# A change to a kernel

A Trainium2 kernel in Tile for eight cores. Each change is traced through the code before it is run; then its result is given, and at the end why.

## The inputs

From the reference program:

~~~python
kernel_name = 'mk_macaron_d1_jaxref_r4_378460'
~~~

The reference program's inputs, by name, type and shape, before any split over the cores:

~~~text
L0_attn_x: bfloat16 [8, 1024, 256]
L0_attn_W_attn: bfloat16 [768, 256]
L0_attn_b_attn: bfloat16 [768]
L0_attn_W_proj: bfloat16 [256, 256]
L0_attn_b_proj: bfloat16 [256]
L0_attn_rel_emb: bfloat16 [32, 16]
L0_ffn_in_proj_w: bfloat16 [768, 256]
L0_ffn_in_proj_b: bfloat16 [768]
L0_ffn_out_proj_w: bfloat16 [256, 256]
L0_ffn_out_proj_b: bfloat16 [256]
L0_ffn_ln1_g: bfloat16 [256]
L0_ffn_ln1_b: bfloat16 [256]
L0_ffn_ln2_g: bfloat16 [256]
L0_ffn_ln2_b: bfloat16 [256]
L0_ffn_wg: bfloat16 [256, 8]
L0_ffn_w1: bfloat16 [8, 256, 1024]
L0_ffn_b1: bfloat16 [8, 1024]
L0_ffn_w2: bfloat16 [8, 1024, 256]
L0_ffn_b2: bfloat16 [8, 256]
~~~

## The kernel

This version passes the check below.

~~~python
import math
import ml_dtypes
import numpy as np
import concourse.bass as bass
import concourse.tile as tile
from concourse import mybir
F32 = mybir.dt.float32
BF = mybir.dt.bfloat16
ACT = mybir.ActivationFunctionType
ALU = mybir.AluOpType
AX = mybir.AxisListType
NCH = 8
LN_EPS = 1e-5
CAP = 1024.0
LIMIT = 72.0
def input_shard_spec():
    ax = ("core_a", "core_b", "hbm")
    return {
        "L0_ffn_w1": (ax, None, None),
        "L0_ffn_b1": (ax, None),
        "L0_ffn_w2": (ax, None, None),
        "L0_ffn_b2": (ax, None),
    }
def _bf_consts():
    p = np.arange(128)
    l, i = p // 16, p % 16
    ident = np.eye(128)
    m1 = (l[:, None] == l[None, :]) & (i[:, None] < i[None, :])
    sel = l[:, None] == np.arange(8)[None, :]
    l64 = np.arange(128) % 8
    rows = (np.arange(128) < 64)[:, None]
    la = (l64[:, None] == l[None, :]) & rows
    lb = (l64[:, None] < l[None, :]) & rows
    k = np.arange(256) % 32
    mask = np.where((p[:, None] % 32) // 8 == k[None, :] // 8, 0.0, -30000.0)
    bones = (p[:, None] // 32 == np.arange(4)[None, :]) & (p[:, None] % 32 < 16)
    return np.concatenate([ident, m1, sel, la, lb, ident[::-1], mask, bones], axis=1).astype(ml_dtypes.bfloat16)
def _lc_table():
    l = np.arange(128) // 16
    r = np.arange(64)
    out = np.zeros((8, 64, 128))
    for c in range(8):
        out[c] = ((r % 8)[:, None] == l[None, :]) & ((r // 8) < c)[:, None]
    return out.astype(ml_dtypes.bfloat16)
def _f_consts():
    return np.broadcast_to(np.arange(8.0), (128, 8)).astype(np.float32)
def _t5_consts():
    t = np.arange(384)
    delta = t - 127
    rp = np.maximum(delta, 0).astype(np.int32)
    with np.errstate(divide="ignore"):
        lg = np.log(rp.astype(np.float32) / np.float32(16) + np.float32(1e-10)).astype(np.float32)
    large = 16 + (lg / np.float32(math.log(8)) * np.float32(16)).astype(np.int32)
    large = np.minimum(large, 31)
    bucket = np.where(rp < 16, rp, large)
    oh = (bucket[None, :] == np.arange(32)[:, None]).astype(np.float32)
    valid = np.broadcast_to((delta >= 0).astype(np.float32), (32, 384))
    return np.concatenate([oh, valid], axis=1).astype(ml_dtypes.bfloat16)
def kernel(tc, ins, outs):
    nc = tc.nc
    out = outs[0]
    with (
        tc.tile_pool(name="const", bufs=1) as cst,
        tc.tile_pool(name="big", bufs=1) as big,
        tc.tile_pool(name="work", bufs=2) as wk,
        tc.tile_pool(name="small", bufs=2) as sm,
        tc.tile_pool(name="dram", bufs=1, space=bass.MemoryType.DRAM) as dram,
        tc.tile_pool(name="ps2", bufs=2, space=bass.MemoryType.PSUM) as ps2,
        tc.tile_pool(name="ps1", bufs=3, space=bass.MemoryType.PSUM) as ps1,
        tc.tile_pool(name="psa", bufs=1, space=bass.MemoryType.PSUM) as psa,
    ):
        _body(tc, nc, ins, out, cst, big, wk, sm, dram, ps2, ps1, psa)
def _body(tc, nc, ins, out, cst, big, wk, sm, dram, ps2, ps1, psa):
    pid = nc.partition_id()
    nc.scalar.preload_act_table_set("natural_log_exp_and_others")
    x = ins["L0_attn_x"]
    def mm(dtype=F32):
        if dtype == F32:
            return ps1.tile([128, 512], F32, tag="mm", name="mm")
        return ps1.tile([128, 1024], BF, tag="mm", name="mmb")
    def sc2(name):
        return ps2.tile([128, 2, 512], F32, tag="sc", name=name)
    xall = big.tile([128, NCH, 256], BF, name="xall", tag="xall")
    xv = x[:, :, :].rearrange("l (j c i) d -> l c i j d", j=8, c=8)
    for l in range(8):
        eng = nc.sync if l % 2 == 0 else nc.scalar
        eng.dma_start(
            out=xall[16 * l : 16 * l + 16, :, :],
            in_=xv[l, bass.ds(pid, 1), :, :, :].rearrange("o i j d -> (o i) j d"),
        )
    cb = cst.tile([128, 908], BF, name="cb")
    nc.sync.dma_start(out=cb[:], in_=nc.inline_tensor(_bf_consts(), name="cbt")[:, :])
    ident = cb[:, 0:128]
    m1 = cb[:, 128:256]
    sel = cb[:, 256:264]
    la = cb[0:64, 264:392]
    lb = cb[0:64, 392:520]
    flip = cb[:, 520:648]
    maskt = cb[:, 648:904]
    bones = cb[:, 904:908]
    wnat = big.tile([128, 16, 256], BF, name="wnat", tag="s8a")
    nc.scalar.dma_start(out=wnat[:, 0:6, :], in_=ins["L0_ffn_in_proj_w"][:, :].rearrange("(m p) d -> p m d", p=128))
    nc.sync.dma_start(out=wnat[:, 6:8, :], in_=ins["L0_ffn_out_proj_w"][:, :].rearrange("(m p) d -> p m d", p=128))
    w12 = big.tile([128, 4096], BF, name="w12", tag="s8b")
    w1n = w12[:, 0:2048].rearrange("p (k f) -> p k f", k=2)
    w2n = w12[:, 2048:4096].rearrange("p (m d) -> p m d", m=8)
    nc.sync.dma_start(out=w1n, in_=ins["L0_ffn_w1"][0, :, :].rearrange("(k p) f -> p k f", p=128))
    nc.sync.dma_start(out=w2n, in_=ins["L0_ffn_w2"][0, :, :].rearrange("(m p) d -> p m d", p=128))
    iota8 = cst.tile([128, 8], F32, name="iota8")
    nc.sync.dma_start(out=iota8[:], in_=nc.inline_tensor(_f_consts(), name="cft")[:, :])
    lc = cst.tile([64, 128], BF, name="lc")
    lct = nc.inline_tensor(_lc_table(), name="lct")
    nc.sync.dma_start(out=lc[:], in_=lct[bass.ds(pid, 1), :, :].rearrange("o p f -> (o p) f"))
    nc.sync.dma_start(out=wnat[:, 8:14, :], in_=ins["L0_attn_W_attn"][:, :].rearrange("(m p) d -> p m d", p=128))
    nc.sync.dma_start(out=wnat[:, 14:16, :], in_=ins["L0_attn_W_proj"][:, :].rearrange("(m p) d -> p m d", p=128))
    t5 = cst.tile([32, 768], BF, name="t5")
    nc.sync.dma_start(out=t5[:], in_=nc.inline_tensor(_t5_consts(), name="t5t")[:, :])
    def colvec(ap, m, name):
        raw = cst.tile([128, m], BF, name=name + "_b")
        with nc.allow_non_contiguous_dma("bias vector"):
            nc.gpsimd.dma_start(out=raw[:], in_=ap.rearrange("(m p) -> p m", p=128))
        return raw
    def rowbc(ap, name, n=128):
        raw = cst.tile([n, 256], BF, name=name)
        nc.gpsimd.dma_start(out=raw[:], in_=ap.rearrange("(o d) -> o d", o=1).to_broadcast([n, 256]))
        return raw
    ipb_b = colvec(ins["L0_ffn_in_proj_b"][:], 6, "ipb")
    obbr = rowbc(ins["L0_ffn_out_proj_b"][:], "obbr", 1)
    g1_b = colvec(ins["L0_ffn_ln1_g"][:], 2, "g1")
    b1ln_c = colvec(ins["L0_ffn_ln1_b"][:], 2, "b1ln")
    wg_b = cst.tile([128, 2, 8], BF, name="wg_b")
    nc.gpsimd.dma_start(out=wg_b[:], in_=ins["L0_ffn_wg"][:, :].rearrange("(k p) e -> p k e", p=128))
    fb1_b = colvec(ins["L0_ffn_b1"][0, :], 8, "fb1")
    fb2 = cst.tile([1, 256], BF, name="fb2")
    nc.gpsimd.dma_start(out=fb2[:], in_=ins["L0_ffn_b2"][:, :])
    g1bc = rowbc(ins["L0_ffn_ln1_g"][:], "g1bc")
    b1bc = rowbc(ins["L0_ffn_ln1_b"][:], "b1bc")
    g2bc = rowbc(ins["L0_ffn_ln2_g"][:], "g2bc")
    b2bc = rowbc(ins["L0_ffn_ln2_b"][:], "b2bc")
    abv_b = colvec(ins["L0_attn_b_attn"][512:768], 2, "abv")
    pbbc = rowbc(ins["L0_attn_b_proj"][:], "pbbc")
    emb = cst.tile([32, 16], BF, name="emb")
    nc.gpsimd.dma_start(out=emb[:], in_=ins["L0_attn_rel_emb"][:, :])
    embT = cst.tile([128, 32], BF, name="embT")
    onec = cst.tile([128, 1], BF, name="onec")
    nc.vector.memset(onec[:], 1.0)
    qb_b = cst.tile([128, 4], BF, name="qb_b")
    nc.gpsimd.memset(qb_b[:], 0.0)
    with nc.allow_non_contiguous_dma("bias vector"):
        for j in range(NCH):
            nc.sync.dma_start(out=embT[16 * j : 16 * j + 16, :], in_=ins["L0_attn_rel_emb"][:, :].rearrange("b h -> h b"))
        bv = ins["L0_attn_b_attn"][0:256].rearrange("(g r d) -> r d g", g=4, r=4)
        for r in range(4):
            nc.gpsimd.dma_start(out=qb_b[32 * r : 32 * r + 16, :], in_=bv[r])
    ipb = cst.tile([128, 2], F32, name="ipb")
    g1c = cst.tile([128, 2], F32, name="g1c")
    qb = cst.tile([128, 4], F32, name="qb")
    g2h, b2h = g2bc, b2bc
    wgs = cst.tile([128, 2, 8], BF, name="wgs")
    nc.gpsimd.tensor_copy(ipb[:], ipb_b[:, 0:2])
    nc.gpsimd.tensor_copy(g1c[:], g1_b[:])
    for k in range(2):
        nc.gpsimd.tensor_scalar(wgs[:, k, :], wg_b[:, k, :], g1c[:, k : k + 1], None, ALU.mult)
    nc.gpsimd.tensor_copy(qb[:], qb_b[:])
    nc.gpsimd.tensor_scalar(g2h[:], g2bc[:], 0.5, None, ALU.mult)
    nc.gpsimd.tensor_scalar(b2h[:], b2bc[:], 0.5, None, ALU.mult)
    eps = cst.tile([128, 1], F32, name="eps")
    nc.vector.memset(eps[:], LN_EPS)
    ones = cst.tile([1, 128], BF, name="ones")
    nc.vector.memset(ones[:], 1.0)
    obr = cst.tile([1, 256], BF, name="obr")
    pbb = cst.tile([128, 256], F32, name="pbb")
    def ln_stats(src, mv, j):
        st = sm.tile([128, 6], F32, tag="bst", name="bst", bufs=4)
        nc.vector.bn_stats(st[:], src)
        nc.vector.bn_aggr(mv[:, j, :], st[:])
    def ln_rstd(mv, n, name, nmr=False):
        lnv = sm.tile([128, n], F32, tag="lnv%d" % n, name="lnv", bufs=3)
        rs = sm.tile([128, n], F32, tag="rs%s%d" % (name, n), name="rs", bufs=3)
        nc.scalar.activation(lnv[:], mv[:, 0:n, 1], ACT.Ln, bias=eps[:])
        nc.scalar.activation(rs[:], lnv[:], ACT.Exp, scale=-0.5)
        if not nmr:
            return rs
        nm = sm.tile([128, n], F32, tag="nm%s%d" % (name, n), name="nm", bufs=3)
        nc.vector.scalar_tensor_tensor(nm[:], mv[:, 0:n, 0], -1.0, rs[:], ALU.mult, ALU.mult)
        return rs, nm
    def evac(eng, dst, src):
        if eng == "v":
            nc.vector.tensor_copy(dst, src)
        else:
            nc.scalar.copy(dst, src)
    ipT = big.tile([128, 2, 768], BF, name="ipT")
    owT = big.tile([128, 2, 256], BF, name="owT")
    waqk = big.tile([128, 2, 2, 16, 32], BF, name="waqk")
    waV = big.tile([128, 2, 256], BF, name="waV")
    wpT = big.tile([128, 2, 256], BF, name="wpT")
    w1T = big.tile([128, 8, 256], BF, name="w1T", tag="s4")
    def transpose_to(dst_list, src_list):
        pt = mm(BF)
        for n, s in enumerate(src_list):
            nc.tensor.transpose(pt[:, 128 * n : 128 * n + 128], s, ident)
        for eng, dst, a, b, rr in dst_list:
            src = pt[:, 128 * a : 128 * b]
            if rr:
                src = src.rearrange(rr[0], **rr[1])
            evac(eng, dst, src)
    def prep_inproj():
        for k in range(2):
            transpose_to(
                [("v" if k else "s", ipT[:, k, :], 0, 6, None)],
                [wnat[:, m, 128 * k : 128 * k + 128] for m in range(6)],
            )
    def prep_outproj():
        transpose_to(
            [("v", owT[:].rearrange("p k d -> p (k d)"), 0, 4, None)],
            [wnat[:, 6 + m, 128 * k : 128 * k + 128] for k in range(2) for m in range(2)],
        )
        ps = mm()
        for k in range(2):
            nc.tensor.matmul(ps[0:1, 0:256], lhsT=ipb_b[:, 4 + k : 5 + k], rhs=owT[:, k, :], start=(k == 0), stop=(k == 1))
        nc.vector.tensor_tensor(obr[:], ps[0:1, 0:256], obbr[:], ALU.add)
    G = [list(range(8))]
    payload = big.tile([128, 2, 256], BF, name="payload", tag="kT")
    brow = big.tile([1, 256], BF, name="brow")
    wall = big.tile([128, 8, 512], BF, name="wall")
    ball = big.tile([8, 256], BF, name="ball")
    cnts = [big.tile([8, 64], BF, name="cnt%d" % f) for f in range(2)]
    cntg = [big.tile([64, 64], BF, name="cntg%d" % f) for f in range(2)]
    xs = [big.tile([128, 2, 256], BF, name="xs%d" % j, tag="xs%d" % j) for j in range(4)]
    xr = [big.tile([128, 2, 256], BF, name="xr%d" % j) for j in range(4)]
    ysn = [big.tile([128, 2, 256], BF, name="ys%d" % j) for j in range(4)]
    yr = [big.tile([128, 2, 256], BF, name="yr%d" % j) for j in range(4)]
    fing = [big.tile([128, 8, 256], BF, name="fing%d" % j) for j in range(NCH)]
    wgb = cst.tile([128, 8], F32, name="wgb")
    def prep_gate():
        ps = mm()
        for k in range(2):
            nc.tensor.matmul(ps[:, 0:8], lhsT=b1ln_c[:, k : k + 1].to_broadcast([128, 128]), rhs=wg_b[:, k, :], start=(k == 0), stop=(k == 1))
        nc.vector.tensor_copy(wgb[:], ps[:, 0:8])
    def prep_expert(cc, sem):
        for q in range(2):
            transpose_to(
                [("s" if q else "v", w1T[:, 4 * q : 4 * q + 4, :].rearrange("p m d -> p (m d)"), 0, 8, None)],
                [w1n[:, k, 128 * (4 * q + m) : 128 * (4 * q + m) + 128] for m in range(4) for k in range(2)],
            )
            yield
        wraw = big.tile([128, 2, 256], BF, name="wraw", tag="ue")
        for db in range(2):
            ps = mm()
            for m in range(8):
                nc.tensor.matmul(ps[:, 0:256], lhsT=w1T[:, m, 128 * db : 128 * db + 128], rhs=w2n[:, m, :], start=(m == 0), stop=(m == 7))
            nc.vector.tensor_scalar(payload[:, db, :], ps[:, 0:256], g1c[:, db : db + 1], None, ALU.mult)
            nc.scalar.copy(wraw[:, db, :], ps[:, 0:256])
            yield
        ps = mm()
        for k in range(2):
            nc.tensor.matmul(ps[0:1, 0:256], lhsT=b1ln_c[:, k : k + 1], rhs=wraw[:, k, :], start=(k == 0), stop=False)
        for m in range(8):
            nc.tensor.matmul(ps[0:1, 0:256], lhsT=fb1_b[:, m : m + 1], rhs=w2n[:, m, :], start=False, stop=(m == 7))
        nc.vector.tensor_tensor(brow[:], ps[0:1, 0:256], fb2[:], ALU.add)
        cc.remote_dma_broadcast_einops(wall[:], payload[:].rearrange("p k d -> p (k d)"), remote_sem=sem, repeat="R p f -> S p R f")
        n = 16
        n += cc.remote_dma_broadcast_einops(ball[:], brow[:], remote_sem=sem, repeat="R p f -> S (R p) f")
        cc.wait_inc(sem, n, acquire=[wall[:], ball[:]])
        yield
    def prep_attn():
        nc.gpsimd.memset(waqk[:], 0.0)
        for s in range(2):
            transpose_to(
                [
                    ("v" if m else "s", waqk[:, s, k, 8 * m : 8 * m + 8, 0:16], 2 * k + m, 2 * k + m + 1, ("p (h d) -> p h d", dict(h=8)))
                    for k in range(2)
                    for m in range(2)
                ],
                [wnat[:, 8 + 2 * s + m, 128 * k : 128 * k + 128] for k in range(2) for m in range(2)],
            )
            yield
        transpose_to(
            [("v", waV[:].rearrange("p k d -> p (k d)"), 0, 4, None), ("s", wpT[:].rearrange("p k d -> p (k d)"), 4, 8, None)],
            [wnat[:, 12 + 2 * w + m, 128 * k : 128 * k + 128] for w in range(2) for k in range(2) for m in range(2)],
        )
        yield
        ps = mm()
        for k in range(2):
            nc.tensor.matmul(ps[:, 0:256], lhsT=abv_b[:, k : k + 1].to_broadcast([128, 128]), rhs=wpT[:, k, :], start=(k == 0), stop=(k == 1))
        nc.vector.tensor_tensor(pbb[:], ps[:, 0:256], pbbc[:], ALU.add)
        yield
    etab = big.tile([128, 16, 256], BF, name="etab")
    def prep_t5():
        ps = mm()
        nc.tensor.matmul(ps[0:16, 0:384], lhsT=emb[:], rhs=t5[:, 0:384], start=True, stop=True)
        ne31 = sm.tile([16, 1], F32, tag="ne31", name="ne31")
        nc.vector.tensor_scalar(ne31[:], embT[0:16, 31:32], -1.0, None, ALU.mult)
        fe = wk.tile([16, 384], F32, tag="s_sb", name="fe", bufs=2)
        nc.scalar.activation(fe[:], ps[0:16, 0:384], ACT.Exp, bias=ne31[:])
        fb = wk.tile([16, 384], BF, tag="pr", name="fb")
        nc.vector.tensor_tensor(fb[:], fe[:], t5[0:16, 384:768], ALU.mult)
        fd = dram.tile([16, 384], BF, name="fd")
        nc.sync.dma_start(out=fd[:], in_=fb[:])
        base = fd[:]
        src = bass.AP(tensor=base.tensor, offset=base.offset, ap=[[1, 128], [384, 16], [1, 256]])
        nc.sync.dma_start(out=etab[:], in_=src)
        safe_limit()
        yield
    class State:
        pass
    def ffn_state(f):
        S = State()
        S.f = f
        S.ps = {}
        S.mT = {}
        S.ohd = dram.tile([8, 1024], BF, name="ohd%d" % f)
        S.y1r = big.tile([128, NCH, 256], BF, name="y1r", tag="y1r")
        S.y1T = big.tile([128, NCH, 2, 128], BF, name="y1T", tag="y1T")
        S.oh = big.tile([128, 8, 8], BF, name="oh", tag="oh")
        S.gv = big.tile([128, 8], F32, name="gv", tag="gv")
        S.lg = big.tile([128, 8, 8], F32, name="lg", tag="lg")
        S.idx = big.tile([128, 8, 8], mybir.dt.uint32, name="idx", tag="idx")
        S.mx = big.tile([128, 8, 8], F32, name="mx", tag="mx")
        S.ohT = big.tile([8, 1024], BF, name="ohT", tag="ohT")
        return S
    def ffn_a(S, js, xin, fine=False, pre=None):
        n = len(js)
        j0 = js[0]
        hs = slice(j0, j0 + n)
        mv = sm.tile([128, 4, 2], F32, tag="mv0", name="mv0")
        for a, j in enumerate(js):
            if pre:
                pre(j)
            ln_stats(xin[j], mv, a)
            if fine and a % 2:
                yield
        rs = ln_rstd(mv, n, "0")
        yield
        xn = wk.tile([128, 4, 256], BF, tag="xn", name="xn")
        for a, j in enumerate(js):
            nc.vector.tensor_scalar(xn[:, a, :], xin[j], mv[:, a, 0:1], rs[:, a : a + 1], ALU.subtract, ALU.mult)
        if fine:
            yield
        xnT = wk.tile([128, 4, 2, 128], BF, tag="xnT", name="xnT")
        st = 2 if fine else n
        for a0 in range(0, n, st):
            pt = mm(BF)
            for a in range(st):
                for k in range(2):
                    nc.tensor.transpose(pt[:, 256 * a + 128 * k : 256 * a + 128 * k + 128], xn[:, a0 + a, 128 * k : 128 * k + 128], ident)
            nc.scalar.copy(
                xnT[:, a0 : a0 + st].rearrange("p a k (i l) -> p (a k) l i", l=8),
                pt[:, 0 : 256 * st].rearrange("p (c l i) -> p c l i", l=8, i=16),
            )
            yield
        qk = wk.tile([128, 4, 512], BF, tag="qk", name="qk")
        for m in range(4):
            ps = mm()
            for k in range(2):
                nc.tensor.matmul(ps[:, 0 : 128 * n], lhsT=ipT[:, k, 128 * m : 128 * m + 128], rhs=xnT[:, 0:n, k, :], start=(k == 0), stop=(k == 1))
            if m < 2:
                nc.scalar.activation(qk[:, m, 0 : 128 * n], ps[:, 0 : 128 * n], ACT.Identity, bias=ipb[:, m : m + 1])
            else:
                nc.vector.tensor_copy(qk[:, m, 0 : 128 * n], ps[:, 0 : 128 * n])
            if fine:
                yield
        if not fine:
            yield
        v = wk.tile([128, 4, 256], BF, tag="v", name="v")
        for t in range(n // 2):
            ps = mm()
            for a in range(2):
                for k in range(2):
                    nc.tensor.matmul(ps[:, 256 * a : 256 * a + 256], lhsT=xnT[:, 2 * t + a, k, :], rhs=ipT[:, k, 512:768], start=(k == 0), stop=(k == 1))
            evac("v" if fine else "s", v[:, 2 * t : 2 * t + 2, :].rearrange("p a d -> p (a d)"), ps[:])
            if fine:
                yield
        if not fine:
            yield
        sc = sc2("sc")
        for par in range(2):
            nc.tensor.matmul(sc[:, par, 0 : 64 * n], lhsT=ident, rhs=maskt[:, 0 : 64 * n], start=True, stop=False, skip_group_check=True)
        for par in range(2):
            for a in range(n):
                for hp in range(2):
                    for b in range(4):
                        c0 = 128 * a + 32 * b
                        nc.tensor.matmul(
                            sc[32 * b : 32 * b + 32, par, 64 * a + 32 * hp : 64 * a + 32 * hp + 32],
                            lhsT=qk[64 * par : 64 * par + 64, hp, c0 : c0 + 32],
                            rhs=qk[64 * par : 64 * par + 64, 2 + hp, c0 : c0 + 32],
                            start=False,
                            stop=True,
                            skip_group_check=True,
                        )
            if fine and n == 4 and par == 0:
                yield
        scv = sc[:, :, 0 : 64 * n].rearrange("p r (g k) -> p r g k", k=32)
        smax = sm.tile([128, 2, 8], F32, tag="smax", name="smax")
        nc.vector.tensor_reduce(smax[:, :, 0 : 2 * n], scv, AX.X, ALU.max)
        s_sb = wk.tile([128, 2, 8, 32], F32, tag="s_sb", name="s_sb", bufs=2)
        nc.vector.tensor_tensor(s_sb[:, :, 0 : 2 * n, :], scv, smax[:, :, 0 : 2 * n].unsqueeze(3).to_broadcast([128, 2, 2 * n, 32]), ALU.subtract)
        yield
        if fine:
            yield
        N = 4 * n
        pr = wk.tile([128, 16, 32], BF, tag="pr", name="pr")
        prv = pr[:, 0:N, :].rearrange("p (r g) k -> p r g k", r=2)
        nc.scalar.activation(prv, s_sb[:, :, 0 : 2 * n, :], ACT.Exp, scale=0.125)
        if fine:
            yield
        ssum = sm.tile([128, 16], F32, tag="ssum", name="ssum")
        nc.vector.tensor_reduce(ssum[:, 0:N], pr[:, 0:N, :], AX.X, ALU.add)
        nc.vector.reciprocal(ssum[:, 0:N], ssum[:, 0:N])
        pn = wk.tile([128, 16, 32], BF, tag="pn", name="pn")
        nc.vector.tensor_tensor(pn[:, 0:N, :], pr[:, 0:N, :], ssum[:, 0:N].unsqueeze(2).to_broadcast([128, N, 32]), ALU.mult)
        pT = wk.tile([128, 512], BF, tag="pT", name="pT")
        nc.vector.transpose(pT[:, 0 : 32 * N], pn[:, 0:N, :].rearrange("p g k -> p (g k)"))
        yield
        if fine:
            yield
        oTs = wk.tile([128, 8, 128], BF, tag="oTs", name="oTs")
        for b2 in range(2):
            oT = sc2("oT")
            for par in range(2):
                for a in range(n):
                    for hp in range(2):
                        h = 2 * hp + par
                        for bb in range(2):
                            b = 2 * b2 + bb
                            nc.tensor.matmul(
                                oT[64 * par : 64 * par + 64, bb, 64 * a + 32 * hp : 64 * a + 32 * hp + 32],
                                lhsT=v[32 * b : 32 * b + 32, a, 64 * h : 64 * h + 64],
                                rhs=pT[32 * b : 32 * b + 32, 32 * (2 * n * par + 2 * a + hp) : 32 * (2 * n * par + 2 * a + hp) + 32],
                                start=True,
                                stop=True,
                                tile_position=(32 * b, 64 * par),
                            )
            for bb in range(2):
                b = 2 * b2 + bb
                src = oT[:, bb, 0 : 64 * n].rearrange("p (g i l) -> p g l i", g=2 * n, i=4)
                dst = oTs[:, 0 : 2 * n, :].rearrange("p g (l i) -> p g l i", l=8)[:, :, :, 4 * b : 4 * b + 4]
                evac("v" if bb else "s", dst, src)
            yield
        mv1 = sm.tile([128, 4, 2], F32, tag="mv1", name="mv1")
        r = sc2("r")
        for a in range(n):
            ra = r[:, a // 2, 256 * (a % 2) : 256 * (a % 2) + 256]
            nc.tensor.matmul(ra, lhsT=ident, rhs=xn[:, a, :], start=True, stop=False)
            nc.tensor.matmul(ra, lhsT=ones[:], rhs=obr[:], start=False, stop=False)
            for hp in range(2):
                nc.tensor.matmul(ra, lhsT=oTs[:, 2 * a + hp, :], rhs=owT[:, hp, :], start=False, stop=(hp == 1))
            if fine and a % 2:
                yield
        for a in range(n):
            ln_stats(r[:, a // 2, 256 * (a % 2) : 256 * (a % 2) + 256], mv1, a)
        if fine:
            yield
        rs1, nm1 = ln_rstd(mv1, n, "1", nmr=True)
        yn = wk.tile([128, 4, 256], BF, tag="yn", name="yn")
        if fine:
            yield
        for a in range(n):
            ra = r[:, a // 2, 256 * (a % 2) : 256 * (a % 2) + 256]
            if a < n // 2:
                nc.scalar.activation(yn[:, a, :], ra, ACT.Identity, bias=nm1[:, a : a + 1], scale=rs1[:, a : a + 1])
            else:
                nc.vector.tensor_scalar(yn[:, a, :], ra, rs1[:, a : a + 1], nm1[:, a : a + 1], ALU.mult, ALU.add)
        yield
        for a0 in range(0, n, st):
            pt = mm(BF)
            for a in range(st):
                for k in range(2):
                    nc.tensor.transpose(pt[:, 256 * a + 128 * k : 256 * a + 128 * k + 128], yn[:, a0 + a, 128 * k : 128 * k + 128], ident)
            evac("v" if fine else "s", S.y1T[:, j0 + a0 : j0 + a0 + st].rearrange("p a k t -> p (a k t)"), pt[:, 0 : 256 * st])
            if fine and a0 + st < n:
                yield
        yv = S.y1r[:, hs, :]
        nc.gpsimd.tensor_tensor(yv, yn[:, 0:n, :], g1bc[:].unsqueeze(1).to_broadcast([128, n, 256]), ALU.mult)
        nc.gpsimd.tensor_tensor(yv, yv, b1bc[:].unsqueeze(1).to_broadcast([128, n, 256]), ALU.add)
        yield
        ps = mm()
        for a, j in enumerate(js):
            for k in range(2):
                nc.tensor.matmul(ps[:, 8 * a : 8 * a + 8], lhsT=S.y1T[:, j, k, :], rhs=wgs[:, k, :], start=(k == 0), stop=(k == 1))
        nc.vector.tensor_tensor(S.lg[:, hs, :], ps[:, 0 : 8 * n].rearrange("p (a e) -> p a e", e=8), wgb[:].unsqueeze(1).to_broadcast([128, n, 8]), ALU.add)
        for j in js:
            nc.vector.max_with_indices(S.mx[:, j, :], S.idx[:, j, :], S.lg[:, j, :])
        if fine:
            yield
        nc.vector.tensor_tensor(S.oh[:, hs, :], iota8[:].unsqueeze(1).to_broadcast([128, n, 8]), S.idx[:, hs, 0:1].to_broadcast([128, n, 8]), ALU.is_equal)
        pt = mm(BF)
        for a, j in enumerate(js):
            nc.tensor.transpose(pt[0:8, 128 * a : 128 * a + 128], S.oh[:, j, :], ident)
        nc.vector.tensor_copy(S.ohT[:, 128 * j0 : 128 * (j0 + n)], pt[0:8, 0 : 128 * n])
        if S.f == 0 or j0 < 6:
            nc.sync.dma_start(out=S.ohd[:, 128 * j0 : 128 * (j0 + n)], in_=S.ohT[:, 128 * j0 : 128 * (j0 + n)])
        dl = sm.tile([128, 4, 8], F32, tag="dl", name="dl")
        nc.vector.tensor_tensor(dl[:, 0:n], S.lg[:, hs, :], S.mx[:, hs, 0:1].to_broadcast([128, n, 8]), ALU.subtract)
        nc.scalar.activation(dl[:, 0:n], dl[:, 0:n], ACT.Exp)
        nc.vector.tensor_reduce(S.gv[:, hs], dl[:, 0:n], AX.X, ALU.add)
        nc.vector.reciprocal(S.gv[:, hs], S.gv[:, hs])
        yield
    def counts_send(S, f, cc, cnt_sem):
        ps = mm()
        ohf = S.oh[:].rearrange("p j e -> p (j e)")
        nc.tensor.matmul(ps[0:8, 0:64], lhsT=sel, rhs=ohf, start=True, stop=True)
        nc.vector.tensor_copy(cnts[f][:], ps[0:8, 0:64])
        n = cc.remote_dma_broadcast_einops(cntg[f][:], cnts[f][:], remote_sem=cnt_sem, repeat="R p f -> S (R p) f")
        cc.wait_inc(cnt_sem, n, acquire=[cntg[f][:]])
    def counts_recv(S, f):
        ohf = S.oh[:].rearrange("p j e -> p (j e)")
        ps = mm()
        lo = ps[:, 0:64]
        cg = cntg[f]
        mms = [(m1, ohf, lo), (lc[:], cg[:], lo)]
        for s in range(1, 8):
            mms.append((la, cg[:, 0 : 64 - 8 * s], ps[:, 8 * s : 64]))
        for jp in range(8):
            mms.append((lb, cg[:, 8 * jp : 8 * jp + 8].unsqueeze(1).to_broadcast([64, 8, 8]), lo.rearrange("p (j e) -> p j e", e=8)))
        for n_, (l_, r_, o_) in enumerate(mms):
            nc.tensor.matmul(o_, lhsT=l_, rhs=r_, start=(n_ == 0), stop=(n_ == len(mms) - 1), skip_group_check=True)
        kp = sm.tile([128, 8, 8], F32, tag="kp", name="kp")
        nc.vector.scalar_tensor_tensor(kp[:], lo.rearrange("p (j e) -> p j e", e=8), CAP, S.oh[:], ALU.is_lt, ALU.mult)
        S.gk = big.tile([128, 8], F32, name="gk", tag="gk")
        nc.vector.tensor_reduce(S.gk[:], kp[:], AX.X, ALU.add)
        nc.vector.tensor_tensor(S.gk[:], S.gk[:], S.gv[:], ALU.mult)
    def ffn_moe(S, j):
        xm = wk.tile([128, 2, 8, 128], BF, tag="xm", name="xm")
        if S.f == 0 or j < 6:
            if j % 2 == 0:
                S.mT[j // 2] = mp = wk.tile([128, 8, 256], BF, tag="mT", name="mT")
                base = S.ohd[:]
                src = bass.AP(tensor=base.tensor, offset=base.offset + 128 * j, ap=[[0, 128], [1024, 8], [1, 256]])
                nc.sync.dma_start(out=mp[:], in_=src)
            mT = S.mT[j // 2][:, :, 128 * (j % 2) : 128 * (j % 2) + 128]
        else:
            mTt = wk.tile([128, 8, 256], BF, tag="mT", name="mT")
            mT = mTt[:, :, 0:128]
            for q in range(2):
                ps = mm()
                for e in range(4):
                    nc.tensor.matmul(ps[:, 128 * e : 128 * e + 128], lhsT=ident[0:8, 4 * q + e : 4 * q + e + 1].to_broadcast([8, 128]), rhs=S.ohT[:, 128 * j : 128 * j + 128], start=True, stop=True)
                nc.scalar.copy(mTt[:, 4 * q : 4 * q + 4, 0:128], ps[:].rearrange("p (e t) -> p e t", e=4))
        for k in range(2):
            nc.vector.tensor_tensor(xm[:, k, :, :], S.y1T[:, j, k, :].unsqueeze(1).to_broadcast([128, 8, 128]), mT, ALU.mult)
        yield
        ps = mm()
        n = 0
        for e in range(8):
            for k in range(2):
                nc.tensor.matmul(ps[:, 0:256], lhsT=xm[:, k, e, :], rhs=wall[:, e, 256 * k : 256 * k + 256], start=(n == 0), stop=False)
                n += 1
        nc.tensor.matmul(ps[:, 0:256], lhsT=S.ohT[:, 128 * j : 128 * j + 128], rhs=ball[:], start=False, stop=True)
        S.ps[j] = ps[:, 0:256]
        if S.f == 1 and j < 6:
            nc.vector.tensor_copy(S.ue[:, j, :], ps[:, 0:256])
            S.ps[j] = S.ue[:, j, :]
        yield
    def ffn_b1(S, j, mv, a):
        r2 = wk.tile([128, 256], F32, tag="r2", name="r2", bufs=3)
        nc.vector.scalar_tensor_tensor(r2[:], S.ps[j], S.gk[:, j : j + 1], S.y1r[:, j, :], ALU.mult, ALU.add)
        ln_stats(r2[:], mv, a)
        return r2
    def ffn_b2(r2, mv, rs, a):
        z = wk.tile([128, 256], BF, tag="z", name="z")
        nc.vector.tensor_scalar(z[:], r2[:], mv[:, a, 0:1], rs[:, a : a + 1], ALU.subtract, ALU.mult)
        nc.vector.tensor_tensor(z[:], z[:], g2h[:], ALU.mult)
        return z
    D = State()
    D.o = {}
    nrm = cst.tile([128, 2, 128], BF, name="nrm")
    thr = cst.tile([128, 1], F32, name="thr")
    flag = cst.tile([128, 1], mybir.dt.int32, name="flag")
    def safe_limit():
        d = sm.tile([128, 32], F32, tag="emd", name="emd", bufs=1)
        rg = sm.tile([128, 2], F32, tag="emr", name="emr", bufs=1)
        nc.vector.tensor_tensor(d[:], embT[:], embT[:, 31:32].to_broadcast([128, 32]), ALU.subtract)
        nc.vector.tensor_reduce(rg[:, 0:1], d[:], AX.X, ALU.max)
        nc.vector.tensor_reduce(rg[:, 1:2], d[:], AX.X, ALU.min)
        nc.vector.scalar_tensor_tensor(rg[:, 0:1], rg[:, 1:2], -1.0, rg[:, 0:1], ALU.mult, ALU.max)
        nc.vector.tensor_scalar(rg[:, 0:1], rg[:, 0:1], -4.0, 4.0 * LIMIT, ALU.mult, ALU.add)
        nc.vector.tensor_scalar(rg[:, 0:1], rg[:, 0:1], 0.0, None, ALU.max)
        nc.vector.tensor_tensor(thr[:], rg[:, 0:1], rg[:, 0:1], ALU.mult)
    def safe_check():
        pt = mm(BF)
        for s in range(2):
            nc.tensor.transpose(pt[:, 128 * s : 128 * s + 128], nrm[:, s, :], ident)
        m2 = sm.tile([128, 2], F32, tag="m2", name="m2", bufs=1)
        nc.vector.tensor_reduce(m2[:], pt[:, 0:256].rearrange("p (s t) -> p s t", s=2), AX.X, ALU.max)
        nc.vector.tensor_tensor(m2[:, 0:1], m2[:, 0:1], m2[:, 1:2], ALU.mult)
        ok = sm.tile([128, 1], BF, tag="ok", name="ok", bufs=1)
        nc.vector.tensor_tensor(ok[:], m2[:, 0:1], thr[:], ALU.is_le)
        ps = mm()
        nc.tensor.matmul(ps[:, 0:1], lhsT=ok[:].to_broadcast([128, 128]), rhs=onec[:], start=True, stop=True)
        nc.vector.tensor_scalar(flag[:], ps[:, 0:1], 127.5, None, ALU.is_lt)
    def slow_attention(rv):
        kT, qT, vv, osl = D.kT, D.qT, D.vv, D.osl
        with tc.If(rv > 0):
            ps = mm()
            nc.tensor.matmul(ps[0:16, 0:384], lhsT=emb[:], rhs=t5[:, 0:384], start=True, stop=True)
            t1 = wk.tile([128, 1024], F32, tag="xm", name="sl1")
            fl, neg = t1[0:16, 0:384], t1[0:16, 384:768]
            nc.vector.tensor_scalar(fl, ps[0:16, 0:384], embT[0:16, 31:32], None, ALU.subtract)
            nc.vector.tensor_tensor(fl, fl, t5[0:16, 384:768], ALU.mult)
            nc.vector.tensor_scalar(neg, t5[0:16, 384:768], 1.0, 30000.0, ALU.subtract, ALU.mult)
            nc.vector.tensor_tensor(fl, fl, neg, ALU.add)
            fld = dram.tile([16, 384], F32, name="fld")
            nc.sync.dma_start(out=fld[:], in_=fl)
            ltd = dram.tile([4, 128, 1024], F32, name="ltd")
            b = fld[:]
            for g in range(4):
                src = bass.AP(tensor=b.tensor, offset=b.offset + 4 * 384 * g, ap=[[1, 128], [384, 4], [1, 256]])
                nc.sync.dma_start(out=ltd[g, :, :].rearrange("p (r x) -> p r x", r=4), in_=src)
            with tc.For_i(0, 4) as g:
                lt = wk.tile([128, 1024], F32, tag="xm", name="lt")
                nc.sync.dma_start(out=lt[:], in_=ltd[bass.ds(g, 1), :, :].rearrange("o p x -> (o p) x"))
                for r in range(4):
                    kq = wk.tile([128, 8, 256], BF, tag="mT", name="slkq")
                    qg = kq[0:32, 0:4, :].rearrange("p a b -> p (a b)")
                    kg = kq[0:32, 4:8, :].rearrange("p a b -> p (a b)")
                    nc.vector.tensor_copy(qg, qT[32 * r : 32 * r + 32, bass.ds(g, 1), :].rearrange("p o t -> p (o t)"))
                    nc.vector.tensor_copy(kg, kT[32 * r : 32 * r + 32, bass.ds(g, 1), :].rearrange("p o t -> p (o t)"))
                    for j in range(NCH):
                        L = 128 * (j + 1)
                        sc = sc2("ssl")
                        scf = sc[:].rearrange("p a b -> p (a b)")
                        for c0 in range(0, L, 512):
                            c1 = min(L, c0 + 512)
                            nc.tensor.matmul(
                                scf[:, c0:c1],
                                lhsT=qg[:, 128 * j : 128 * j + 128],
                                rhs=kg[:, c0:c1],
                                start=True,
                                stop=True,
                            )
                        s = wk.tile([128, 1024], F32, tag="xm", name="sls")
                        for kb in range(j + 1):
                            w = slice(128 * kb, 128 * kb + 128)
                            if kb >= j - 1:
                                x0 = 256 * r + 128 * (j - kb)
                                nc.vector.scalar_tensor_tensor(s[:, w], scf[:, w], 0.25, lt[:, x0 : x0 + 128], ALU.mult, ALU.add)
                            else:
                                nc.vector.tensor_scalar(s[:, w], scf[:, w], 0.25, None, ALU.mult)
                        mx = sm.tile([128, 1], F32, tag="slm", name="slm")
                        nc.vector.tensor_reduce(mx[:], s[:, 0:L], AX.X, ALU.max)
                        nc.vector.tensor_scalar(mx[:], mx[:], -1.0, None, ALU.mult)
                        p = wk.tile([128, 8, 128], BF, tag="p", name="slp", bufs=4)
                        pf = p[:].rearrange("p a b -> p (a b)")
                        nc.scalar.activation(pf[:, 0:L], s[:, 0:L], ACT.Exp, bias=mx[:])
                        pt = mm(BF)
                        for kb in range(j + 1):
                            nc.tensor.transpose(pt[:, 128 * kb : 128 * kb + 128], p[:, kb, :], ident)
                        pq = wk.tile([128, 8, 128], BF, tag="p", name="slq", bufs=4)
                        nc.vector.tensor_copy(pq[:].rearrange("p a b -> p (a b)")[:, 0:L], pt[:, 0:L])
                        ps = mm()
                        vg = vv[:].rearrange("p j (g r) d -> p j g r d", r=4)
                        for kb in range(j + 1):
                            nc.tensor.matmul(ps[:, 0:17], lhsT=pq[:, kb, :], rhs=vg[:, kb, bass.ds(g, 1), r, :].rearrange("p o d -> p (o d)"), start=(kb == 0), stop=(kb == j))
                        rc = sm.tile([128, 1], F32, tag="slr", name="slr")
                        nc.vector.reciprocal(rc[:], ps[:, 16:17])
                        og = osl[:].rearrange("p j (g r d) -> p j g r d", g=4, r=4)
                        nc.vector.tensor_scalar(og[:, j, bass.ds(g, 1), r, :].rearrange("p o d -> p (o d)"), ps[:, 0:16], rc[:], None, ALU.mult)
    def attn_in(j):
        kT, qT, vv = D.kT, D.qT, D.vv
        xj = xr[j // 2][:, j % 2, :]
        pt = mm(BF)
        for w, idn in ((0, ident), (1, flip)):
            for k in range(2):
                nc.tensor.matmul(
                    pt[:, 256 * w + 128 * k : 256 * w + 128 * k + 128],
                    lhsT=xj[:, 128 * k : 128 * k + 128],
                    rhs=idn,
                    is_transpose=True,
                    start=True,
                    stop=True,
                )
        xT = wk.tile([128, 2, 2, 128], BF, tag="xT", name="xT")
        nc.vector.tensor_copy(xT[:], pt[:, 0:512].rearrange("p (w k t) -> p w k t", w=2, k=2))
        yield
        for s, dst in ((0, qT), (1, kT)):
            ps = mm()
            for g in range(4):
                for k in range(2):
                    nc.tensor.matmul(
                        ps[:, 128 * g : 128 * g + 128],
                        lhsT=waqk[:, s, k, 4 * g : 4 * g + 4, :].rearrange("p h d -> p (h d)"),
                        rhs=xT[:, s, k, :],
                        start=(k == 0),
                        stop=(k == 1),
                    )
            dj = dst[:, :, 128 * j : 128 * j + 128]
            pv = ps[:].rearrange("p (g t) -> p g t", g=4)
            if s == 0:
                nc.vector.tensor_tensor(dj, pv, qb[:].unsqueeze(2).to_broadcast([128, 4, 128]), ALU.add)
            else:
                nc.scalar.copy(dj, pv)
        ps = mm()
        for k in range(2):
            nc.tensor.matmul(ps[:, 0:256], lhsT=xT[:, 1, k, :], rhs=waV[:, k, :], start=(k == 0), stop=(k == 1))
        nc.vector.tensor_copy(vv[:, j, :, 0:16], ps[:, 0:256].rearrange("p (h d) -> p h d", d=16))
        ps = mm()
        for s, dst in ((0, qT), (1, kT)):
            sq = wk.tile([128, 4, 128], BF, tag="sq", name="sq")
            dj = dst[:, :, 128 * j : 128 * j + 128]
            nc.gpsimd.tensor_tensor(sq[:], dj, dj, ALU.mult)
            for g in range(4):
                nc.tensor.matmul(ps[:, 16 * s + 4 * g : 16 * s + 4 * g + 4], lhsT=sq[:, g, :], rhs=bones, start=True, stop=True)
        js = slice(16 * j, 16 * j + 16)
        nc.vector.tensor_copy(nrm[:, 0, js], ps[:, 0:16])
        if j == 0:
            nc.vector.tensor_copy(nrm[:, 1, js], ps[:, 16:32])
        else:
            nc.vector.tensor_tensor(nrm[:, 1, js], nrm[:, 1, 16 * j - 16 : 16 * j], ps[:, 16:32], ALU.max)
        yield
    def attn(j):
        kT, qT, vv = D.kT, D.qT, D.vv
        av = psa.tile([128, 16, 17], F32, tag="av", name="av")
        first = [True]
        def weighted(kb, rp, pm):
            for r2 in range(2):
                for g in range(4):
                    h = 4 * g + 2 * rp + r2
                    nc.tensor.matmul(
                        av[:, h, :],
                        lhsT=pm[:, 4 * r2 + g, :],
                        rhs=vv[:, kb, h, :],
                        start=first[0],
                        stop=(kb == j),
                        skip_group_check=True,
                    )
                    first[0] = False
        pend = []
        for kb in range(j, -1, -1):
            for rp in range(2):
                sc = sc2("sca")
                for g in range(4):
                    for r2 in range(2):
                        r = 2 * rp + r2
                        nc.tensor.matmul(
                            sc[:, r2, 128 * g : 128 * g + 128],
                            lhsT=kT[32 * r : 32 * r + 32, g, 128 * kb : 128 * kb + 128],
                            rhs=qT[32 * r : 32 * r + 32, g, 128 * j : 128 * j + 128],
                            start=True,
                            stop=True,
                            tile_position=(32 * r, 0),
                        )
                p = wk.tile([128, 8, 128], BF, tag="p", name="p", bufs=4)
                nc.scalar.activation(p[:].rearrange("p g t -> p (g t)"), sc[:].rearrange("p a b -> p (a b)"), ACT.Exp, scale=0.25)
                if kb >= j - 1:
                    x0 = 0 if kb == j else 128
                    nc.vector.tensor_tensor(
                        p[:].rearrange("p (r g) t -> p r g t", r=2),
                        p[:].rearrange("p (r g) t -> p r g t", r=2),
                        etab[:].rearrange("p (g r) x -> p r g x", r=4)[:, 2 * rp : 2 * rp + 2, :, x0 : x0 + 128],
                        ALU.mult,
                    )
                pend.append((kb, rp, p))
                if len(pend) > 2:
                    weighted(*pend.pop(0))
                yield
        for t in pend:
            weighted(*t)
        rec = sm.tile([128, 16], F32, tag="rec", name="rec")
        nc.vector.reciprocal(rec[:], av[:, :, 16])
        D.o[j] = o = wk.tile([128, 16, 16], BF, tag="o", name="o", bufs=4)
        nc.vector.tensor_tensor(o[:], av[:, :, 0:16], rec[:].unsqueeze(2).to_broadcast([128, 16, 16]), ALU.mult)
        yield
    def attn_out(j):
        of = D.o[j][:].rearrange("p h d -> p (h d)")
        if True:
            nc.vector.copy_predicated(of, flag[:].to_broadcast([128, 256]), D.osl[:, j, :])
        pt = mm(BF)
        for k in range(2):
            nc.tensor.transpose(pt[:, 128 * k : 128 * k + 128], of[:, 128 * k : 128 * k + 128], ident)
        oT2 = wk.tile([128, 2, 128], BF, tag="oT2", name="oT2")
        nc.vector.tensor_copy(oT2[:], pt[:, 0:256].rearrange("p (k t) -> p k t", k=2))
        ps = mm()
        for k in range(2):
            nc.tensor.matmul(ps[:, 0:256], lhsT=oT2[:, k, :], rhs=wpT[:, k, :], start=(k == 0), stop=(k == 1))
        nc.vector.tensor_tensor(ysn[j // 2][:, j % 2, :], ps[:, 0:256], pbb[:], ALU.add)
        yield
    def run(*lanes):
        live = [list(t) for t in lanes]
        while live:
            for t in list(live):
                for _ in range(t[1]):
                    try:
                        next(t[0])
                    except StopIteration:
                        live.remove(t)
                        break
    def chain(*gens):
        for g in gens:
            yield from g
    so = [wall[:], ball[:], cntg[0][:], cntg[1][:]]
    so += [t[:] for t in xr] + [t[:] for t in yr] + [t[:] for t in fing]
    E = mybir.EngineType
    with tc.collective(replica_groups=G, shared_outs=so, sems=19) as cc:
        sems = list(cc.sems)
        sem_w, sem_c, sem_x, sem_y, sem_f = sems[0], sems[1:3], sems[3:7], sems[7:11], sems[11:19]
        S1 = ffn_state(0)
        xin1 = [xall[:, j, :] for j in range(NCH)]
        def prep0():
            prep_outproj()
            yield
            prep_gate()
            yield
        a0, a1 = ffn_a(S1, [0, 1, 2, 3], xin1), ffn_a(S1, [4, 5, 6, 7], xin1)
        next(a0)
        prep_inproj()
        next(a1)
        run((chain(a0), 1), (chain(a1), 1), (chain(prep0(), prep_expert(cc, sem_w), prep_attn(), prep_t5()), 1))
        counts_send(S1, 0, cc, sem_c[0])
        x1 = big.tile([128, NCH, 256], F32, name="x1", tag="s8a")
        nc.gpsimd.tensor_tensor(x1[:], xall[:], b2h[:].unsqueeze(1).to_broadcast([128, NCH, 256]), ALU.add)
        D.kT = big.tile([128, 4, 1024], BF, name="kT", tag="kT")
        D.qT = big.tile([128, 4, 1024], BF, name="qT", tag="s8b")
        D.vv = big.tile([128, NCH, 16, 17], BF, name="vv", tag="s4")
        nc.gpsimd.memset(D.vv[:, :, :, 16:17], 1.0)
        osl = big.tile([128, NCH, 256], BF, name="osl", tag="xall")
        nc.gpsimd.memset(osl[:], 0.0)
        D.osl = osl
        def ffn1_pair(p):
            js = [2 * p, 2 * p + 1]
            mv = sm.tile([128, 2, 2], F32, tag="mv2", name="mv2")
            r2s = []
            ms = [ffn_moe(S1, j) for j in js]
            for m in ms:
                next(m)
            yield
            for m in ms:
                next(m, None)
            if p == 0:
                counts_recv(S1, 0)
            for a, j in enumerate(js):
                r2s.append(ffn_b1(S1, j, mv, a))
            rs = ln_rstd(mv, 2, "2")
            yield
            mv3 = sm.tile([128, 2, 2], F32, tag="mv3", name="mv3")
            for a, j in enumerate(js):
                z = ffn_b2(r2s[a], mv, rs, a)
                nc.vector.tensor_tensor(x1[:, j, :], z[:], x1[:, j, :], ALU.add)
                ln_stats(x1[:, j, :], mv3, a)
            rs = ln_rstd(mv3, 2, "3")
            yield
            for a, j in enumerate(js):
                nc.vector.tensor_scalar(xs[p][:, a, :], x1[:, j, :], mv3[:, a, 0:1], rs[:, a : a + 1], ALU.subtract, ALU.mult)
            n = cc.remote_dma_broadcast_einops(xr[p][:].rearrange("p a d -> p (a d)"), xs[p][:].rearrange("p a d -> p (a d)"), remote_sem=sem_x[p], rearrange="R (S p) f -> S (R p) f")
            cc.wait_inc(sem_x[p], n, acquire=[xr[p][:]])
            yield
        def attn_send(p):
            n = cc.remote_dma_broadcast_einops(yr[p][:].rearrange("p a d -> p (a d)"), ysn[p][:].rearrange("p a d -> p (a d)"), remote_sem=sem_y[p], rearrange="R (S p) f -> S (R p) f")
            cc.wait_inc(sem_y[p], n, acquire=[yr[p][:]])
        def attn_pair(p):
            for j in (2 * p, 2 * p + 1):
                yield from attn(j)
                yield from attn_out(j)
            attn_send(p)
            yield
        def ret(ps_):
            for p in ps_:
                for a in range(2):
                    j = 2 * p + a
                    nc.vector.tensor_tensor(x1[:, j, :], x1[:, j, :], yr[p][:, a, :], ALU.add)
            yield
        def tail_bias(js):
            for j in js:
                nc.gpsimd.tensor_tensor(x1[:, j, :], x1[:, j, :], b2h[:], ALU.add)
            yield
        def ain(p):
            yield from attn_in(2 * p)
            yield from attn_in(2 * p + 1)
        xin2 = [x1[:, j, :] for j in range(NCH)]
        S2 = ffn_state(1)
        S2.ue = big.tile([128, 6, 256], BF, name="ue", tag="ue")
        def add_y(j):
            nc.vector.tensor_tensor(x1[:, j, :], x1[:, j, :], yr[j // 2][:, j % 2, :], ALU.add)
        def a2(js, fine=True):
            yield from ffn_a(S2, js, xin2, fine, add_y)
            yield from tail_bias(js)
            for j in js:
                if j < 6:
                    yield from ffn_moe(S2, j)
        def idle(n):
            for _ in range(n):
                yield
        run((ffn1_pair(0), 1))
        run((ffn1_pair(1), 1))
        run((ain(0), 1))
        run((ffn1_pair(2), 1), (chain(attn(0), attn(1)), 2))
        run((ain(1), 1))
        run((ffn1_pair(3), 1), (attn(2), 2))
        run((ain(2), 1))
        run((ain(3), 1))
        safe_check()
        run((attn(3), 1))
        rv = nc.values_load(flag[0:1, 0:1], min_val=0, max_val=1)
        slow_attention(rv)
        for j in range(4):
            run((attn_out(j), 1))
            if j % 2:
                attn_send(j // 2)
        with tc.manual_schedule(engines={E.PE, E.Activation, E.DVE}):
            run((chain(attn_pair(2), attn_pair(3)), 3), (chain(idle(2), a2([0, 1, 2, 3]), idle(3), a2([4, 5])), 4))
        run((a2([6, 7], False), 1))
        counts_send(S2, 1, cc, sem_c[1])
        fin = [big.tile([128, 2, 256], BF, name="fin%d" % p, tag="xs%d" % p) for p in range(4)]
        def ffn2_pair(p):
            js = [2 * p, 2 * p + 1]
            mv = sm.tile([128, 2, 2], F32, tag="mv2", name="mv2")
            r2s = []
            ms = [ffn_moe(S2, j) for j in js if j >= 6]
            for m in ms:
                next(m)
            yield
            for m in ms:
                next(m, None)
            if p == 0:
                counts_recv(S2, 1)
            for a, j in enumerate(js):
                r2s.append(ffn_b1(S2, j, mv, a))
            rs = ln_rstd(mv, 2, "2")
            yield
            for a, j in enumerate(js):
                z = ffn_b2(r2s[a], mv, rs, a)
                nc.vector.tensor_tensor(fin[p][:, a, :], z[:], x1[:, j, :], ALU.add)
                n = cc.remote_dma_broadcast_einops(fing[j][:], fin[p][:, a, :], remote_sem=sem_f[j], repeat="R p f -> S p R f")
                cc.wait_inc(sem_f[j], n, acquire=[fing[j][:]])
                for l in range(8):
                    eng = nc.sync
                    eng.dma_start(
                        out=out[l, 128 * j : 128 * j + 128, :].rearrange("(c i) d -> i c d", c=8),
                        in_=fing[j][16 * l : 16 * l + 16, :, :],
                    )
            yield
        prev = None
        gens = [ffn2_pair(p) for p in range(4)]
        next(gens[0])
        for p in range(4):
            next(gens[p])
            if p < 3:
                next(gens[p + 1])
            next(gens[p])
~~~

## The check

Each version is built for the chip and then run in the instruction-level simulator with its race detector on. The run must end, and the outputs must be finite and agree with the reference within bounds. A version can fail by a data race, a semaphore race, a deadlock, NaN or inf, wrong values, a read of memory that it has not written, or a refusal by the build. The simulator fills memory that was never written with NaN and refuses most reads of bytes that still belong to an earlier tile. Tile gives a tile its slot at its first write; tiles of one tag take their slots in the order in which the code first writes them, while other ready work may be reordered; a deadlock over slots is found when the kernel is built. The race detector takes semaphore waits and drains, with what follows from them, as order. Queue order serves between TensorE's matmuls and transposes, except in the row-tile case below; on another engine it does not order a compute instruction's write after an earlier compute instruction's read, whatever the distance. It also counts as data races, when nothing orders them, two engines on one PSUM bank and 32-partition quadrant, reads included; two matmuls from different row tiles of one tiling mode into one bank and quadrant; and two Pool instructions in which different Q7 cores both read or both write the same 16 partitions, the cores being counted from each operand's start partition. A wait on an engine's compute instruction covers its earlier compute instructions. Most reads of SBUF or PSUM bytes last written under another tensor's name are refused, padding included.

## Change 1, to the kernel above

~~~diff
--- before.py
+++ after.py
@@ -66,7 +66,7 @@
         tc.tile_pool(name="small", bufs=2) as sm,
         tc.tile_pool(name="dram", bufs=1, space=bass.MemoryType.DRAM) as dram,
         tc.tile_pool(name="ps2", bufs=2, space=bass.MemoryType.PSUM) as ps2,
-        tc.tile_pool(name="ps1", bufs=3, space=bass.MemoryType.PSUM) as ps1,
+        tc.tile_pool(name="ps1", bufs=2, space=bass.MemoryType.PSUM) as ps1,
         tc.tile_pool(name="psa", bufs=1, space=bass.MemoryType.PSUM) as psa,
     ):
         _body(tc, nc, ins, out, cst, big, wk, sm, dram, ps2, ps1, psa)
@@ -521,7 +521,7 @@
         S.gk = big.tile([128, 8], F32, name="gk", tag="gk")
         nc.vector.tensor_reduce(S.gk[:], kp[:], AX.X, ALU.add)
         nc.vector.tensor_tensor(S.gk[:], S.gk[:], S.gv[:], ALU.mult)
-    def ffn_moe(S, j):
+    def ffn_moe(S, j, fine=False):
         xm = wk.tile([128, 2, 8, 128], BF, tag="xm", name="xm")
         if S.f == 0 or j < 6:
             if j % 2 == 0:
@@ -538,15 +538,22 @@
                 for e in range(4):
                     nc.tensor.matmul(ps[:, 128 * e : 128 * e + 128], lhsT=ident[0:8, 4 * q + e : 4 * q + e + 1].to_broadcast([8, 128]), rhs=S.ohT[:, 128 * j : 128 * j + 128], start=True, stop=True)
                 nc.scalar.copy(mTt[:, 4 * q : 4 * q + 4, 0:128], ps[:].rearrange("p (e t) -> p e t", e=4))
+        if fine:
+            yield
         for k in range(2):
             nc.vector.tensor_tensor(xm[:, k, :, :], S.y1T[:, j, k, :].unsqueeze(1).to_broadcast([128, 8, 128]), mT, ALU.mult)
-        yield
-        ps = mm()
+            if fine:
+                yield
+        if not fine:
+            yield
+        ps = psa.tile([128, 512], F32, tag="me", name="me") if fine or j % 2 == 0 else mm()
         n = 0
         for e in range(8):
             for k in range(2):
                 nc.tensor.matmul(ps[:, 0:256], lhsT=xm[:, k, e, :], rhs=wall[:, e, 256 * k : 256 * k + 256], start=(n == 0), stop=False)
                 n += 1
+                if fine and n % 4 == 0:
+                    yield
         nc.tensor.matmul(ps[:, 0:256], lhsT=S.ohT[:, 128 * j : 128 * j + 128], rhs=ball[:], start=False, stop=True)
         S.ps[j] = ps[:, 0:256]
         if S.f == 1 and j < 6:
@@ -777,10 +784,13 @@
         nc.vector.tensor_tensor(ysn[j // 2][:, j % 2, :], ps[:, 0:256], pbb[:], ALU.add)
         yield
     def run(*lanes):
-        live = [list(t) for t in lanes]
+        live = [[g, rate, 0.0] for g, rate in lanes]
         while live:
+            top = max(t[1] for t in live)
             for t in list(live):
-                for _ in range(t[1]):
+                t[2] += t[1] / top
+                while t[2] > 0.999:
+                    t[2] -= 1.0
                     try:
                         next(t[0])
                     except StopIteration:
@@ -877,7 +887,7 @@
             yield from tail_bias(js)
             for j in js:
                 if j < 6:
-                    yield from ffn_moe(S2, j)
+                    yield from ffn_moe(S2, j, fine)
         def idle(n):
             for _ in range(n):
                 yield
@@ -898,7 +908,7 @@
             if j % 2:
                 attn_send(j // 2)
         with tc.manual_schedule(engines={E.PE, E.Activation, E.DVE}):
-            run((chain(attn_pair(2), attn_pair(3)), 3), (chain(idle(2), a2([0, 1, 2, 3]), idle(3), a2([4, 5])), 4))
+            run((chain(attn_pair(2), attn_pair(3)), 1), (chain(idle(4), a2([0, 1, 2, 3]), idle(3), a2([4, 5])), 1.6))
         run((a2([6, 7], False), 1))
         counts_send(S2, 1, cc, sem_c[1])
         fin = [big.tile([128, 2, 256], BF, name="fin%d" % p, tag="xs%d" % p) for p in range(4)]
~~~

### Trace

1. The hunks, in order.
 - `ps1` goes from `bufs=3` to `bufs=2` (tag "mm").
 - `ffn_moe` gains `fine`, with extra yields before, between and inside the `xm` multiplies and the expert matmuls. Its result tile becomes `psa.tile([128, 512], F32, tag="me")` when `fine or j % 2 == 0`, else `mm()`.
 - `run` becomes a fractional-rate scheduler of lanes.
 - `a2` passes `fine` on to `ffn_moe`.
 - The manual-schedule run has rates 1 and 1.6 with `idle(4)`, in place of 3 and 4 with `idle(2)`.

2. PSUM space. Tag "sc" is [128,2,512] F32: 4096 bytes, two banks, times two slots, so 4 banks. "mm" is 2048 bytes in either dtype, times two: 2 banks. In `psa`, "av" is 16*17*4 = 1088 bytes, padded to one bank, and "me" is exactly 2048 bytes: 2 banks. The sum is 8 of the 8 banks that the Trainium skill's PSUM page gives. Before it was 4+3+1 = 8. The space fits exactly.

3. Does any stretch of code need three "mm" tiles alive at once?
 - In `ffn_a`, every `mm` tile is filled and evacuated before the next yield, one at a time. `attn_in`, `attn_out`, the prep functions and `counts_send` do the same. `safe_check` reads `pt` before `ps` is written.
 - The tiles held longest are those in `S.ps[j]`. In `ffn1_pair(0)` the second `next` gives j=0 the "me" slot and j=1 an "mm" slot. `counts_recv` then takes a second "mm" and `kp` reads it. `ffn_b1` afterwards reads j=0 and j=1. That is two "mm" and one "me", all available.
 - Pairs 1 to 3 hold one "me" and one "mm", with no `counts_recv`. The `attn` lane beside pairs 2 and 3 takes "sc" and "av" only.
 - In `ffn2_pair(3)`, the first `next` runs four `mm` tiles for `mTt`, each evacuated by `nc.scalar.copy`. The second takes "me" for j=6 and "mm" for j=7. `ffn2_pair(0)` has no moe generator, so `counts_recv` needs one "mm".
 - In `slow_attention`, `pt` is copied to `pq` before `ps` is filled. Two slots suffice there too.
 The peak in code order is two.

4. Could "me", with one slot, block itself? Its first writes come in code order: S1 j=0,2,4,6, then S2 j=0..5 fine, then S2 j=6. Each S1 tile is last read by `ffn_b1` in its own pair, and pair p ends before pair p+1 starts. Each fine tile is read by `nc.vector.tensor_copy(S.ue[:, j, :], ps[:, 0:256])` and replaced in `S.ps[j]`, before the next j's generator starts. Only the a2 lane uses "me" in the manual region. At no point are two alive.

5. Open accumulation across yields. The 16 expert matmuls now let attention matmuls between them. Does another `start=True` clear their written bits? The Trainium skill's PSUM page states that the first matmul of a group clears the whole 2 KiB bank over its quadrants. "me" has its own bank, and the interleaved attention groups write "sc", "av" and "mm" banks. The group's own start is at n==0, and the ball matmul ends it with `stop=True`. Columns 256 to 511 are neither written nor read. The partial sum survives.

6. Bank conflicts. While the group is open, DVE and ACT read other banks. DVE reads "me" only through the copy to `ue` or through `ffn_b1`, which depends on that tile. The next writer of the slot waits for its release. An "mm" slot is also reused only after its reader, so fewer slots means longer waits, not less order.

7. Yield counts of `ffn_moe`. With `fine` false: one yield after `xm`, one at the end. The `next(m)`, `next(m, None)` pair in `ffn1_pair` and `ffn2_pair` therefore still reaches the matmuls. With `fine` true: 1 + 2 + 4 (n = 4, 8, 12, 16) + 1 = 8, consumed by `yield from`.

8. `run`. With equal rates each accumulator reaches 1.0, above 0.999, and steps once as before. With rates 1 and 2, the first lane gains 0.5 per round and first steps in round 2, after one attention step. `attn(0)` and `attn(1)` read `kT`, `qT` and `vv` columns from `ain(0)`, already issued, so the shift is harmless. `attn(2)` needs block 2, which comes from `ain(1)`, also earlier. After a lane ends, `top` is recomputed. A removed lane breaks out of the inner loop, so no `next` follows on it.

9. The risk in the new rates: does `a2([4, 5])` read `yr[2]` before `attn_send(2)` is written in code order? `add_y(4)` reads `yr[2]`.
 - Attention lane: `attn(4)` has 10+1 steps, `attn_out(4)` 1, `attn(5)` 12+1, `attn_out(5)` 1: 26. `attn_send(2)` runs in step 27.
 - a2 lane: `ffn_a` with n=4 yields 2 (stats), 1, 1, 2 (`xnT`), 4 (`qk`), 2 (`v`), 1 (`sc`), 2, 1, 2, 2 (`oTs`), 2 (`r`), 1, 1, 1, 1, 1, 1, 1: 29. `tail_bias` adds 1 and four fine moe calls add 32, giving 62. With `idle(4)` and `idle(3)`, 69 steps precede, so `add_y(4)` runs in round 70.
 - The attention lane gains 1/1.6 = 0.625 per round. By round 70 it has taken floor(43.75) = 43 steps. 43 exceeds 27, so the send and its `wait_inc` with `acquire` stand earlier.
 `add_y(0..3)` reads `yr[0]` and `yr[1]`, sent before the region. `a2([6, 7])` comes after the whole run, so `yr[3]` has been sent.

10. Fixed order on PE, ACT and DVE in the manual region: can code order itself exceed a tag's slots? The a2 lane holds at most one "sc" tile across a yield (`sc` at par 0, or `r`). The attention lane fills and reads its own within one step: two in all. "p" keeps at most three of four slots. `xm` and `mT` have two slots and only the a2 lane uses them here: `mp` for j=4 takes the slot of j=0, whose last read, at j=1, is long past. Code order is executable, so no cycle appears.

11. Reads of unwritten bytes. `xm` halves k=0 and k=1 are both written before the first expert matmul. `mT` is assigned at even j before its yield and used at j+1. `S.ue[:, j, :]` is written for j=0..5 before `ffn2_pair`. The new operands are fp32 PSUM outputs of TensorE with 256 columns, read by DVE with one PSUM input: legal.

12. Weighing. No fault was found. The riskiest new accesses are `add_y(4)` on `yr[2]` under the new rates, closed by step 27 preceding round 70, and the open "me" group, closed by its private bank. The two-slot "mm" pool is met exactly at `counts_recv`. The forecast is that the version passes.

Verdict before the run: it passes the check (chance of passing: 90 in 100).

### Result

The version passed the check.

## Why change 1 passed

A near version deadlocked:

~~~text
concourse.bass_interp.DeadlockException: Deadlock detected!
Tile mm_1073 (needed by I-1074, InstMatmult from kernel.py::518) is waiting for a slot of tag 'mm' (without tag= or offset=, a tile's tag is its name) of pool 'ps1' (bufs=2); all of that tag's slots are held by mm_1037, mm_1055.
Tile xm_1321 (needed by I-1324, InstTensorTensor from kernel.py::544) is waiting for a slot of tag 'xm' (without tag= or offset=, a tile's tag is its name) of pool 'work' (bufs=2); all of that tag's slots are held by xm_1134, xm_1139.
If the tiles on a line above must be live at the same time, raise bufs= for their tag or give some of them another tag.
[cut]
~~~

From that version to this one:

~~~diff
--- before.py
+++ after.py
@@ -547,5 +547,5 @@
         if not fine:
             yield
-        ps = psa.tile([128, 512], F32, tag="me", name="me") if fine else mm()
+        ps = psa.tile([128, 512], F32, tag="me", name="me") if fine or j % 2 == 0 else mm()
         n = 0
         for e in range(8):
~~~

The tightest place is `ffn1_pair(0)` with `bufs=2` on `ps1`. After the second `next`, both `S.ps[j]` are held until `ffn_b1` reads them. `ffn_b1` also needs `S.gk`, which `counts_recv(S1, 0)` computes from a further `mm` tile. If j=0 and j=1 both sit in `mm`, the third waits for a slot, the slots wait for `ffn_b1`, and `ffn_b1` waits for the third: a cycle.

`if fine or j % 2 == 0` puts j=0 in the "me" slot, so j=1 and `counts_recv` take the two `mm` slots. The near version had `if fine` alone. Its message shows that cycle: mm_1073, needed by a matmul, waits while mm_1037 and mm_1055 hold the tag. By the hunk headers, `kernel.py::518` is the matmul of `counts_recv`, three lines above `S.gk = big.tile(...)` at line 521, so mm_1073 is its tile. The holders are the two expert results of `ffn1_pair(0)`: the numbers 1037, 1055 and 1073 are 18 apart, which is one tile and the 16 expert matmuls and one ball matmul that fill it, and `ffn2_pair(0)` runs no `ffn_moe` before its `counts_recv`. The wait of xm_1321 is likely a consequence.

The rule, that a tag's tiles share its `bufs` slots and that unreleased tiles block the next when they hold all of that tag's slots, comes from the message. The before-version was protected by `bufs=3`. The added "me" bank brings PSUM to 4+2+1+1 = 8 banks, the count on the Trainium skill's PSUM page. The deadlocked version gave no program. The passing version was run in the simulator only; on a chip it is not run.

The trace in hindsight. The deciding step is 3: it gives j=0 the "me" slot, j=1 one `mm` and `counts_recv` the second, and finds a peak of two. Step 12 repeats that the pool is met exactly there, though it ranks `add_y(4)` and the open group as the riskiest accesses; the near version shows the slot count was the edge. Recounted and confirmed: 8 banks, 29 yields in the fine `ffn_a`, 8 per fine `ffn_moe`, 62 plus 7 making 69, the send in step 27, and 43 attention steps by round 70. The pass settles the build's slot question in steps 4 and 10 and the full PSUM in step 2. No step rested on left-out lines.

To carry over. When a PSUM tag loses a slot, count the tiles of that tag alive together at each point where one tile's reader needs a value computed through another tile of the same tag, as `ffn_b1` needs `S.gk` from `counts_recv`.
